# A change to a kernel

A Trainium2 kernel in raw Bass. Each change is traced through the code before it is run; then its result is given, and at the end why.

## The inputs

From the reference program:

~~~python
kernel_name = 'mk_flamingo_gated_d4_seqx_r4_3864b2'
~~~

The reference program's inputs, by name, type and shape:

~~~text
x: float32 [8, 256, 512]
ctx_2048: float32 [8, 256, 512]
g_xattn: float32 [4]
g_ffn: float32 [4]
L0_xattn_w: float32 [512]
L0_xattn_u: float32 [512]
L0_ffn_w_gate_up: float32 [2816, 512]
L0_ffn_w_down: float32 [512, 1408]
L0_ffn_norm_weight: float32 [512]
L1_xattn_Wq: float32 [512, 512]
L1_xattn_Wg: float32 [512, 512]
L1_xattn_bg: float32 [512]
L1_xattn_Wkv: float32 [1024, 512]
L1_xattn_Wo: float32 [512, 512]
L1_ffn_ln_gamma: float32 [512]
L1_ffn_ln_beta: float32 [512]
L1_ffn_spline_bases: float32 [64, 8, 16]
L1_ffn_spline_slopes: float32 [64, 8, 16]
L1_ffn_output_scale: float32 [64]
L2_xattn_time_decay: float32 [512]
L2_xattn_time_first: float32 [512]
L2_ffn_router_w: float32 [8, 512]
L2_ffn_down_w: float32 [8, 16, 512]
L2_ffn_up_w: float32 [8, 512, 16]
L3_xattn_decay: float32 []
L3_xattn_W_in: float32 [512, 512]
L3_xattn_b_in: float32 [512]
L3_xattn_W_out: float32 [512, 512]
L3_xattn_b_out: float32 [512]
L3_xattn_gamma: float32 [512]
L3_xattn_beta: float32 [512]
L3_ffn_Wq: float32 [512, 512]
L3_ffn_keys: float32 [4, 128, 2, 64]
L3_ffn_e_down: float32 [4096, 512]
L3_ffn_e_up: float32 [4096, 512]
~~~

## The kernel

This version passes the check below. Parts that the changes do not touch are left out, as marked.

~~~python
from contextlib import ExitStack
import concourse.bass as bass
from concourse import mybir
ALU = mybir.AluOpType
ACT = mybir.ActivationFunctionType
F32 = mybir.dt.float32
BF16 = mybir.dt.bfloat16
F32R = mybir.dt.float32r
U32 = mybir.dt.uint32
AX = mybir.AxisListType
P = 128
B, T, D = 8, 256, 512
N = B * T
# ... lines 14 to 34 left out
    def sem(self, name):
        s = self.ctx.enter_context(self.nc.semaphore(f"{self.name}_{name}"))
        self.sems.append(s)
        return s
# ... lines 39 to 88 left out
def wkv_phase(nc, R, A, name, gate, w_name, u_name, KV=None, rows_dram=None):
    ph = Phase(nc, name)
    first = KV is not None
    X, ident, tg, stats = R["X"], R["ident"], R["tg"], R["stats"]
    HD = 32
    SHIFT, CAP = 20.0, 62.0
    GT = NT // 4 if first else NT
    NG = NT // GT
    m, var, rstd, root, w1, w2, nm = (ph.sb(n, [P, NT]) for n in ("m", "var", "rstd", "root", "w1", "w2", "nm"))
    w, u, a, eu, kb, lam, ntg = (ph.sb(n, [P, DC]) for n in ("w", "u", "a", "eu", "kb", "lam", "ntg"))
    V = [ph.sb(f"V{k}", [P, DC, T]) for k in range(3)]
    xn = [ph.sb(f"xn{h}", [P, TB, D]) for h in range(2)]
    ek = [ph.sb(f"ek{h}", [P, DC, T]) for h in range(2)]
    ev, p, q, den, s, r, y = (ph.sb(n, [P, DC, T]) for n in ("ev", "p", "q", "den", "s", "r", "y"))
    KS = 1 if first else 2
    k_ps = [ph.ps(f"k_ps{h}", [P, DC, T]) for h in range(KS)]
    y_ps = [ph.ps(f"y_ps{j}", [P, DC, P]) for j in range(TB)]
    wu_in, v_in = ph.sem("wu_in"), [ph.sem(f"v_in{k}") for k in range(3)]
    step, var_ready, lnv_ready, rooted, nm_ready = (ph.sem(n) for n in ("step", "var", "lnv", "rooted", "nm"))
    made, w_min, w_ready, u_ready, edge = (ph.sem(n) for n in ("made", "w_min", "w_ready", "u_ready", "edge"))
    xn_ready, turned, ek_ready, ev_ready, q_ready, p_ready = (ph.sem(n) for n in ("xn", "turned", "ek", "ev", "q", "p"))
    den_ready, s_ready, p0_ready, ln_ready, r_ready = (ph.sem(n) for n in ("den", "s", "p0", "ln", "r"))
    t_ready, m_ready, y_ready, yT_ready, x_ready = (ph.sem(n) for n in ("t", "mr", "y", "yT", "x"))
    if first:
        g = ph.sb("g", [P, 8])
        W, LT, tio = ph.sb("W", [P, DC, 2 * D]), ph.sb("LT", [P, DC, T]), ph.sb("tio", [P, T])
        kc = ph.sb("kc", [P, DC, T])
        E = [ph.sb(f"E{h}", [P, DC, T]) for h in range(2)]
        se = [ph.sb(f"se{j}", [P, D]) for j in range(2)]
        sk = [[ph.sb(f"sk{h}{j}", [P, D]) for j in range(2)] for h in range(2)]
        sv = [[ph.sb(f"sv{h}{j}", [P, DC, 2, P]) for j in range(2)] for h in range(2)]
# ... lines 120 to 127 stand in the diff
        EB = A["L3_ffn_e_down"].shape[0]
        EU = EB // B
        ed, eo = [ph.sb(f"ed{k}", [P, DC, P]) for k in range(2)], [ph.sb(f"eo{k}", [P, DC, P]) for k in range(2)]
        e_ps = [ph.ps(f"e_ps{k}", [P, DC, P]) for k in range(2)]
        ed_in, eo_out = [ph.sem(f"ed_in{k}") for k in range(2)], [ph.sem(f"eo_out{k}") for k in range(2)]
        e_turned, eo_ready = ph.sem("e_turned"), ph.sem("eo_ready")
    block = ph.start()
    @block.sync
    def _(sp):
        ctxT = A["ctxT"].rearrange("(c p) n -> p c n", p=P)
        def load_v(b):
            sp.dma_start(V[b % 3][:, :, :], ctxT[:, :, b * T:(b + 1) * T]).then_inc(v_in[b % 3], 16)
# ... lines 140 to 159 stand in the diff
        if first:
            load_x(2)
            load_x(3)
        for b in range(3, B):
            sp.wait_ge(s_ready, b - 2)
            sp.wait_ge(p0_ready, b - 2)
            if first:
                sp.wait_ge(vp_ready, 2 * (b - 2))
            load_v(b)
    @block.tensor
    def _(pe):
        def turn(b):
            pe.wait_ge(xn_ready, b + 1)
            if b >= KS:
                pe.wait_ge(kc_ready if first else ek_ready, b + 1 - KS)
            for c in range(DC):
                for j in range(TB):
                    last = pe.transpose(k_ps[b % KS][:, c, j * P:(j + 1) * P], xn[b % 2][:, j, c * P:(c + 1) * P], ident[:, :])
            last.then_inc(turned, 1)
        def turn_back(b):
            pe.wait_ge(y_ready, b + 1)
            for j in range(TB):
                if b:
                    pe.wait_ge(x_ready, TB * (b - 1) + j + 1)
                for c in range(DC):
                    last = pe.transpose(y_ps[j][:, c, :], y[:, c, j * P:(j + 1) * P], ident[:, :])
                last.then_inc(yT_ready, 1)
        def project_k(b, j):
            if j == 0:
                pe.wait_ge(v_in[b % 3], 16 * (b // 3 + 1))
            if b:
                pe.wait_ge(sk_ready, 2 * (b - 1) + j + 1)
            for c in range(DC):
                last = pe.matmul(kp_ps[j][:, :], lhsT=V[b % 3][:, c, j * P:(j + 1) * P], rhs=W[:, c, 0:D],
                                 start=(c == 0), stop=(c == DC - 1))
            last.then_inc(kp_ready, 1)
        def project_v(b, j):
            if 2 * b + j:
                pe.wait_ge(sv_ready, 2 * b + j)
            for c in range(DC):
                last = pe.matmul(vp_ps[:, :], lhsT=V[b % 3][:, c, j * P:(j + 1) * P], rhs=W[:, c, D:2 * D],
                                 start=(c == 0), stop=(c == DC - 1))
            last.then_inc(vp_ready, 1)
        def add_up(b, k):
            pe.wait_ge(sk_ready, 2 * b + 2)
            pe.wait_ge(sv_ready, 2 * b + 2)
            if 2 * b + k:
                pe.wait_ge(KV_ready, 2 * b + k)
            for g_ in range(2):
                for j in range(2):
                    n = 2 * k + g_
                    last = pe.matmul(s_ps[:, g_, :, :], lhsT=sk[b % 2][j][:, n * P:(n + 1) * P], rhs=sv[b % 2][j][:, n, :, :],
                                     start=(j == 0), stop=(j == 1))
            last.then_inc(S_ready, 1)
        def turn_rows(e):
            k = e % 2
            pe.wait_ge(ed_in[k], 16 * (e // 2 + 1))
            if e >= 2:
                pe.wait_ge(eo_ready, e - 1)
            for c in range(DC):
# ... lines 220 to 252 stand in the diff
            add_up(B - 1, 0)
        turn_back(B - 1)
        if first:
            add_up(B - 1, 1)
    @block.scalar
    def _(act):
        def roots(k):
            sl = slice(k * GT, (k + 1) * GT)
            act.wait_ge(var_ready, k + 1)
            act.activation(root[:, sl], var[:, sl], ACT.Ln).then_inc(lnv_ready, 1)
            act.wait_ge(lnv_ready, k + 1)
            act.activation(rstd[:, sl], root[:, sl], ACT.Exp, scale=-0.5).then_inc(rooted, 1)
        def normalise(b):
            if b % (GT // TB) == 0:
                act.wait_ge(nm_ready, b // (GT // TB) + 1)
            if b >= 2:
                act.wait_ge(turned, b - 1)
            for j in range(TB):
                t = TB * b + j
                last = act.activation(xn[b % 2][:, j, :], X[:, t, :], ACT.Identity, bias=nm[:, t:t + 1], scale=rstd[:, t:t + 1])
            last.then_inc(xn_ready, 1)
        def weigh(b):
            h = b % 2
            if b >= 2:
# ... lines 277 to 280 left out
            if first:
                act.wait_ge(kc_ready, b + 1)
                act.activation(ek[h][:, :, :], kc[:, :, :], ACT.Exp, bias=kb[:, 0:1]).then_inc(ek_ready, 1)
                act.wait_ge(kb_ready, b + 1)
                act.activation(E[h][:, :, :], E[h][:, :, :], ACT.Exp, bias=kb[:, 0:1]).then_inc(E_ready, 1)
# ... lines 286 to 302 left out
        def keep_rows(e):
            k = e % 2
            act.wait_ge(e_turned, e + 1)
            if e >= 2:
                act.wait_ge(eo_out[k], 16 * (e // 2))
            act.activation(eo[k][:, :, :], e_ps[k][:, :, :], ACT.Copy).then_inc(eo_ready, 1)
        def context_k(b, j):
            act.wait_ge(kp_ready, 2 * b + j + 1)
            if b:
                act.wait_ge(sk_ready, 2 * b + j - 1)
            act.activation(se[j][:, :], kp_ps[j][:, :], ACT.Relu, scale=-1.0).then_inc(sr_ready, 1)
            act.wait_ge(sr_ready, 2 * b + j + 1)
            act.activation(se[j][:, :], se[j][:, :], ACT.Exp, scale=-1.0).then_inc(se_ready, 1)
        def context_v(b, j):
            act.wait_ge(vp_ready, 2 * b + j + 1)
            if b >= 2:
                act.wait_ge(S_ready, 2 * (b - 1))
            act.activation(sv[b % 2][j][:, :, 0, :], vp_ps[:, :].rearrange("p (g e) -> p g e", g=DC), ACT.Copy).then_inc(sv_ready, 1)
        def keep(b, k):
            act.wait_ge(S_ready, 2 * b + k + 1)
            for n in range(P // HD):
                d = slice(n * HD, (n + 1) * HD)
                last = act.activation(KV[d, 4 * b + 2 * k:4 * b + 2 * k + 2, :].rearrange("p a (b n) -> p a b n", b=2)[:, :, :, d],
                                      s_ps[d, :, :, d], ACT.Copy)
            last.then_inc(KV_ready, 1)
        if first:
# ... lines 329 to 361 stand in the diff
                for e in range(EU * i, EU * i + 2):
                    keep_rows(e)
# ... lines 364 to 379 stand in the diff
    @block.gpsimd
    def _(pool):
        if first:
            pool.memset(ident[:, :], 0.0).then_inc(zeroed, 1)
            pool.iota(tio[:, :], pattern=[[1, T]], base=0, channel_multiplier=0, allow_small_or_imprecise_dtypes=True).then_inc(edge, 1)
            pool.wait_ge(zeroed, 1)
            pool.affine_select(out=ident[:, :], in_=ident[:, :], compare_op=ALU.not_equal, fill=1.0, base=0,
                               pattern=[[-1, P]], channel_multiplier=1).then_inc(zeroed, 1)
            pool.memset(R["ones"][:, :], 1.0)
            pool.memset(R["magic"][:, 0:1], MAGIC)
            pool.memset(R["magic"][:, 1:2], -MAGIC)
# ... lines 391 to 398 stand in the diff
                    pool.wait_ge(e_turned, e - 1)
                pool.dma_start(ed[e % 2][:, :, :], A["L3_ffn_e_down"][e]).then_inc(ed_in[e % 2], 16)
            for e in range(2):
                load(e)
            for e in range(EB):
                pool.wait_ge(eo_ready, e + 1)
                pool.dma_start(rows_dram[e * P:(e + 1) * P, :], eo[e % 2][:, :, :].rearrange("p c k -> p (c k)")).then_inc(eo_out[e % 2], 16)
                if e + 2 < EB:
                    load(e + 2)
            for k in range(2):
                pool.wait_ge(eo_out[k], 16 * (EB // 2))
    @block.vector
    def _(dve):
        def row_group(k, n):
            sl = slice(k * GT, (k + 1) * GT)
            if first:
                dve.wait_ge(x_in[k], 16)
                for t in range(k * GT, (k + 1) * GT):
                    last = dve.bn_stats(stats[:, t, :], X[:, t, :])
                last.then_inc(step, 1)
                n += 1
                dve.wait_ge(step, n)
            n = row_chain(dve, stats[:, sl, :], m[:, sl], var[:, sl], w1[:, sl], w2[:, sl], step, n)
            dve.wait_ge(step, n)
            dve.sem_inc(var_ready, 1)
            dve.wait_ge(rooted, k + 1)
            dve.tensor_tensor(w1[:, sl], rstd[:, sl], rstd[:, sl], ALU.mult).then_inc(step, 1)
            dve.wait_ge(step, n + 1)
            dve.scalar_tensor_tensor(w1[:, sl], w1[:, sl], -0.5, var[:, sl], ALU.mult, ALU.mult).then_inc(step, 1)
            dve.wait_ge(step, n + 2)
            dve.scalar_tensor_tensor(rstd[:, sl], w1[:, sl], 1.5, rstd[:, sl], ALU.add, ALU.mult).then_inc(step, 1)
            dve.wait_ge(step, n + 3)
            dve.scalar_tensor_tensor(nm[:, sl], m[:, sl], -1.0, rstd[:, sl], ALU.mult, ALU.mult).then_inc(nm_ready, 1)
            return n + 3
        def make_keys(b):
            h = b % 2
            dve.wait_ge(turned, b + 1)
            if b:
                dve.wait_ge(ek_ready, b)
                dve.wait_ge(kb_ready, b)
            dve.tensor_tensor(kc[:, :, :], k_ps[0][:, :, :], LT[:, :, :], ALU.add).then_inc(kc_ready, 1)
            dve.wait_ge(kc_ready, b + 1)
            if b >= 2:
                dve.wait_ge(s_ready, b - 1)
            for c in range(DC):
                last = dve.tensor_scalar(E[h][:, c, :], kc[:, c, :], u[:, c:c + 1], CAP, ALU.add, ALU.min)
            last.then_inc(kb_ready, 1)
# ... lines 446 to 466 left out
        def ratio(b):
# ... lines 468 to 471 left out
            if first:
                dve.wait_ge(E_ready, b + 1)
                dve.tensor_tensor(den[:, :, :], E[h][:, :, :], q[:, :, :], ALU.add).then_inc(den_ready, 1)
                dve.wait_ge(den_ready, b + 1)
                dve.tensor_tensor(E[h][:, :, :], E[h][:, :, :], V[b % 3][:, :, :], ALU.mult).then_inc(EV_ready, 1)
# ... lines 477 to 484 left out
            if first:
                dve.wait_ge(EV_ready, b + 1)
                dve.tensor_tensor(s[:, :, :], E[h][:, :, :], p[:, :, :], ALU.add).then_inc(s_ready, 1)
# ... lines 488 to 494 left out
            dve.wait_ge(s_ready, b + 1)
            if b:
                dve.wait_ge(yT_ready, TB * b)
            dve.tensor_tensor(y[:, :, :], s[:, :, :], r[:, :, :], ALU.mult).then_inc(m_ready, 1)
            dve.wait_ge(t_ready, b + 1)
            dve.wait_ge(m_ready, b + 1)
            dve.scalar_tensor_tensor(y[:, :, :], den[:, :, :], -2.0, y[:, :, :], ALU.add, ALU.mult).then_inc(y_ready, 1)
        def add_to_x(b):
            for j in range(TB):
                t = TB * b + j
                dve.wait_ge(yT_ready, t + 1)
                dve.scalar_tensor_tensor(X[:, t, :], y_ps[j][:, :, :].rearrange("p c n -> p (c n)"),
                                         ntg[:, 0:1], X[:, t, :], ALU.mult, ALU.add).then_inc(x_ready, 1)
            for j in range(TB):
                t = TB * b + j
                dve.wait_ge(x_ready, t + 1)
                dve.bn_stats(stats[:, t, :], X[:, t, :])
        def context(b, j):
            n = 2 * b + j
            dve.wait_ge(se_ready, n + 1)
            if b >= 2:
                dve.wait_ge(S_ready, 2 * (b - 1))
            dve.scalar_tensor_tensor(sk[b % 2][j][:, :], kp_ps[j][:, :], 0.0, se[j][:, :], ALU.max, ALU.add).then_inc(sk_ready, 1)
        dve.memset(q[:, :, 0:1], 1.0).then_inc(edge, 1)
# ... lines 519 to 524 stand in the diff
            dve.tensor_scalar(w[:, :], w[:, :], 0.0, None, ALU.min).then_inc(w_min, 1)
            dve.tensor_tensor(u[:, :], u[:, :], lam[:, :], ALU.add).then_inc(step, 1)
            dve.wait_ge(edge, 2)
# ... lines 528 to 538 stand in the diff
            dve.tensor_scalar(kb[:, :], u[:, :], SHIFT + 19.0, 83.0, ALU.max, ALU.min).then_inc(made, 1)
            dve.wait_ge(made, 1)
            dve.tensor_scalar(kb[:, :], kb[:, :], -1.0, 19.0, ALU.mult, ALU.add).then_inc(u_ready, 1)
# ... lines 542 to 547 stand in the diff
            if first and i + 1 < B:
                make_keys(i + 1)
            sums(i)
            if first:
                context(i, 0)
            ratio(i)
# ... lines 554 to 560 stand in the diff
                value(i + 1)
            invert(i)
        add_to_x(B - 1)
    ph.end()
def ternary_phase(nc, R, A, wgu_q, wd_q, unit):
    ph = Phase(nc, "ternary")
    F = A["L0_ffn_w_downT"].shape[0]
    FC = F // P
    wgu, wd = ph.sb("wgu", [P, DC, 2 * F]), ph.sb("wd", [P, FC, D])
    junk = ph.sb("junk", [P, 2 * F], BF16)
    sums, tot, scale = ph.sb("sums", [P, DC + 1]), ph.sb("tot", [P, 2]), ph.sb("scale", [P, 2])
    s_ps = ph.ps("s_ps", [P, DC + 1])
    wgu_in, wd_in = [ph.sem(f"wgu_in{c}") for c in range(DC)], ph.sem("wd_in")
    summed, d_summed, added, step = ph.sem("summed"), ph.sem("d_summed"), ph.sem("added"), ph.sem("step")
    scaled, clipped, rounded, done = ph.sem("scaled"), ph.sem("clipped"), ph.sem("rounded"), ph.sem("done")
    block = ph.start()
    wd1, wd1_q = wd[:, :, :].rearrange("p f n -> p (f n)"), wd_q[:, :, :].rearrange("p f n -> p (f n)")
    parts = [(wgu[:, c, :], wgu_q[:, c, :], 0) for c in range(DC)]
    parts += [(wd1[:, k:k + 2 * F], wd1_q[:, k:k + 2 * F], 1) for k in range(0, FC * D, 2 * F)]
    own = 3
    @block.sync
    def _(sp):
        for c in range(DC):
            sp.dma_start(wgu[:, c, :], A["L0_ffn_w_gate_upT"][c * P:(c + 1) * P, :]).then_inc(wgu_in[c], 16)
# ... lines 585 to 626 left out
def bitnet_phase(nc, R, A, wgu_q, wd_q, unit, gate):
    ph = Phase(nc, "L0f")
    X, identb, tg, stats, magic = R["X"], R["identb"], R["tg"], R["stats"], R["magic"]
    F = wd_q.shape[1] * P
    FC = F // P
    CH = [(j, min(512, F - j)) for j in range(0, F, 512)]
# ... lines 633 to 645 left out
    nw_in, step, asked, rooted = ph.sem("nw_in"), ph.sem("step"), ph.sem("asked"), ph.sem("rooted")
# ... lines 647 to 666 left out
    def _(pe):
        def turn(n, h):
            pe.wait_ge(xq_ready, n + 3)
            pe.wait_ge(xqT_ready, n + 2)
            for c in range(DC):
                last = pe.transpose(x_ps[:, c, :], xq[h][:, c * P:(c + 1) * P], identb[:, :])
            last.then_inc(x_turned, 1)
# ... lines 674 to 698 left out
        def one(n, h):
# ... lines 700 to 703 left out
            if within(n, 3):
                turn(n + 3, 1 - h)
            down(n, h)
        turn(0, 0)
        turn(1, 1)
        for j in range(NCH):
            up(0, 0, j)
        turn(2, 0)
# ... lines 712 to 767 left out
    def _(dve):
# ... lines 769 to 783 left out
        dve.tensor_scalar(unit[:, 2:3], unit[:, 1:2], tg[:, gate:gate + 1], None, ALU.mult).then_inc(step, 1)
        dve.wait_ge(step, n + 2)
        dve.wait_ge(nw_in, 16)
        def at(a, n, k=None):
# ... lines 788 to 859 left out
def linear_attention_phase(nc, R, A, KV, gate):
    ph = Phase(nc, "L1x")
    X, ident, tg, stats = R["X"], R["ident"], R["tg"], R["stats"]
    NP = B // 2
# ... lines 864 to 873 left out
    w_in, step, asked, rooted = ph.sem("w_in"), ph.sem("step"), ph.sem("asked"), ph.sem("rooted")
# ... lines 875 to 885 left out
    def _(pool):
        with pool.Fori(0, NP) as i:
            for h in range(2):
                pool.wait_ge(nd_ready, before(i, h))
                pool.tensor_copy(kv[h][:, :, :, :].rearrange("p g a n -> p g (a n)"),
                                 KV[:, bass.ds((2 * i + h) * DC, DC), :]).then_inc(kv_ready, 1)
    @block.tensor
    def _(pe):
        def turn(i, h):
            pe.wait_ge(xn_ready, here(i, h))
            for j in range(TB):
                for c in range(DC):
                    last = pe.transpose(t_ps[j][:, c, :], xn[h][:, j, c * P:(c + 1) * P], ident[:, :])
            last.then_inc(x_turned, 1)
# ... lines 900 to 929 left out
        def unit(now, prev, nxt):
            project(*now)
            if nxt:
                if prev:
                    pe.wait_ge(x_ready, here(*prev) - 1)
                turn(*nxt)
# ... lines 936 to 941 left out
        turn(0, 0)
# ... lines 943 to 985 left out
    def _(dve):
# ... lines 987 to 992 left out
        def normalise(i, h):
            dve.wait_ge(x_turned, before(i, h))
            for j in range(TB):
                t = (2 * i + h) * TB + j
                last = dve.tensor_scalar(xn[h][:, j, :], X[:, t, :], m[:, bass.ds(t, 1)], rstd[:, bass.ds(t, 1)],
                                         ALU.subtract, ALU.mult)
            last.then_inc(xn_ready, 1)
        def out(i, h):
            dve.wait_ge(o_ready, here(i, h))
            for j in range(TB):
                t = (2 * i + h) * TB + j
                last = dve.scalar_tensor_tensor(X[:, t, :], t_ps[j][:, :, :].rearrange("p c n -> p (c n)"),
                                                tg[:, gate:gate + 1], X[:, t, :], ALU.mult, ALU.add)
# ... lines 1006 to 1011 left out
        def unit(now, prev, nxt):
            i, h = now
            if nxt:
                normalise(*nxt)
# ... lines 1016 to 1028 left out
        normalise(0, 0)
# ... lines 1030 to 1036 left out
def linker(eng, sem, at=0):
# ... lines 1038 to 1044 left out
def spline_phase(nc, R, A, gate, mean):
    ph = Phase(nc, "L1f")
    X, ident, ones, tg, stats = R["X"], R["ident"], R["ones"], R["tg"], R["stats"]
# ... lines 1048 to 1071 left out
    step, chain, asked, rooted = ph.sem("step"), ph.sem("chain"), ph.sem("asked"), ph.sem("rooted")
# ... lines 1073 to 1082 left out
    wsel, bi = ph.sb("wsel", [P, NT, B]), ph.sb("bi", [P, DC])
    s8, sT, mT = ph.sb("s8", [B, D]), ph.sb("sT", [P, DC, B]), ph.sb("mT", [P, DC, B])
    c_ps = ph.ps("c_ps", [P, 2, DC, B])
    c_in, w_in, b_in, d_in = [ph.sem(f"c_in{k}") for k in range(2)], ph.sem("w_in"), ph.sem("b_in"), ph.sem("d_in")
    kept, wsel_made, summed, copied, turned, turned_back, mixed, mixed_back, proj = (
        ph.sem(n) for n in ("kept", "wsel", "summed", "copied", "turned", "turned_back", "mixed", "mixed_back", "proj"))
# ... lines 1089 to 1130 left out
    def _(pe):
# ... lines 1132 to 1156 left out
        for t in range(NT):
            if t % (NT // 2) == 0:
                pe.wait_ge(c_in[t // (NT // 2)], 16)
            last = pe.matmul(s_ps[0:B, :], lhsT=wsel[:, t, :], rhs=C[:, t, :], start=(t == 0), stop=(t == NT - 1))
        last.then_inc(summed, 1)
        pe.wait_ge(copied, 1)
        for c in range(DC):
            last = pe.transpose(c_ps[:, 0, c, :], s8[:, c * P:(c + 1) * P], ident[0:B, 0:B])
# ... lines 1165 to 1172 left out
        for c in range(DC):
            last = pe.matmul(s_ps[0:B, :], lhsT=mT[:, c, :], rhs=Wo[:, c, :], start=(c == 0), stop=(c == DC - 1))
        last.then_inc(proj, 1)
    @block.scalar
    def _(act):
# ... lines 1178 to 1198 left out
        act.activation(s8[:, :], s_ps[0:B, :], ACT.Copy).then_inc(copied, 1)
# ... lines 1200 to 1205 left out
        act.activation(mean[:, :], s_ps[0:B, :], ACT.Copy)
    @block.vector
    def _(dve):
# ... lines 1209 to 1220 left out
        link(dve.tensor_scalar(keep[:, :], r1[:, :], tg[:, gate:gate + 1], 1.0, ALU.mult, ALU.add))
        link(dve.tensor_tensor(shift[:, :], m[:, :], r1[:, :], ALU.mult))
        link(dve.tensor_scalar(shift[:, :], shift[:, :], tg[:, gate:gate + 1], -1.0, ALU.mult, ALU.mult))
# ... lines 1224 to 1233 left out
        def normalise(i):
            for h in range(2):
                t = 2 * i + h
                dve.scalar_tensor_tensor(XF[:, t, :], X[:, t, :], m[:, bass.ds(t, 1)], gamma[:, :],
                                         ALU.subtract, ALU.mult).then_inc(xg_ready, 1)
            for h in range(2):
                t = 2 * i + h
                dve.wait_ge(xg_ready, here(i, h))
                dve.scalar_tensor_tensor(XF[:, t, :], XF[:, t, :], r2[:, bass.ds(t, 1)], beta[:, :],
                                         ALU.mult, ALU.add).then_inc(xb_ready, 1)
# ... lines 1244 to 1247 left out
        normalise(0)
        with dve.Fori(0, NP - 1) as i:
            normalise(i + 1)
# ... lines 1251 to 1296 left out
        for b in range(B):
# ... lines 1298 to 1323 left out
        dve.tensor_scalar(DL[:, :, :], DL[:, :, :], tg[:, gate:gate + 1], None, ALU.mult).then_inc(dl_made, 1)
# ... lines 1325 to 1335 left out
def experts_phase(nc, R, A, gate):
    ph = Phase(nc, "L2f")
    X, ident, tg, stats = R["X"], R["ident"], R["tg"], R["stats"]
    E, I = 8, 16
    EI = E * I
# ... lines 1341 to 1343 left out
    W, up = ph.sb("W", [P, DC, EI + E]), ph.sb("up", [P, D])
    H, LG = ph.sb("H", [P, NT, EI]), ph.sb("LG", [P, NT, E])
    MX, WT, FI, K1, MK, RM = ph.sb("MX", [P, NT]), ph.sb("WT", [P, NT, E]), ph.sb("FI", [P, E]), ph.sb("K1", [P, NT, E]), ph.sb("MK", [P, NT, E]), ph.sb("RM", [P, NT, E])
# ... lines 1347 to 1350 left out
    h_ps = [ph.ps(f"h_ps{h}", [P, EI + E]) for h in range(2)]
    a_ps = [ph.ps(f"a_ps{h}", [P, P]) for h in range(2)]
    o_ps = [ph.ps(f"o_ps{h}", [P, D]) for h in range(2)]
    w_in, step, chain, asked, rooted, iota_made = (ph.sem(n) for n in ("w_in", "step", "chain", "asked", "rooted", "iota"))
# ... lines 1355 to 1359 left out
    def _(sp):
        sp.dma_start(W[:, :, 0:EI], A["L2_ffn_downT"].rearrange("(c p) n -> p c n", p=P)).then_inc(w_in, 16)
        sp.dma_start(W[:, :, EI:EI + E], A["L2_ffn_routerT"].rearrange("(c p) n -> p c n", p=P)).then_inc(w_in, 16)
        sp.dma_start(up[:, :], A["L2_ffn_up"]).then_inc(w_in, 16)
    @block.gpsimd
    def _(pool):
        pool.iota(FI[:, :], pattern=[[-1, E]], base=E, channel_multiplier=0, allow_small_or_imprecise_dtypes=True).then_inc(iota_made, 1)
    @block.tensor
    def _(pe):
        pe.wait_ge(w_in, 48)
        def turn(i):
            for h in range(2):
                pe.wait_ge(xn_ready, here(i, h))
                pe.wait_ge(xT_ready, before(i, h))
                for c in range(DC):
                    last = pe.transpose(t_ps[h][:, c, :], xn[h][:, c * P:(c + 1) * P], ident[:, :])
                last.then_inc(turned, 1)
        def down(i):
            for h in range(2):
# ... lines 1379 to 1381 left out
                for c in range(DC):
                    last = pe.matmul(h_ps[h][:, :], lhsT=xT[h][:, c, :], rhs=W[:, c, :], start=(c == 0), stop=(c == DC - 1))
# ... lines 1384 to 1394 left out
        turn(0)
        with pe.Fori(0, NP - 1) as i:
            turn(i + 1)
# ... lines 1398 to 1405 left out
    def _(act):
        act.wait_ge(asked, 1)
        act.activation(root[:, :], var[:, :], ACT.Sqrt).then_inc(rooted, 1)
        act.activation(w3[:, :], tg[:, 0:1], ACT.Silu)
# ... lines 1410 to 1413 left out
        def keep_hidden(i, h):
            act.wait_ge(h_ready, here(i, h))
            act.activation(H[:, 2 * i + h, :], h_ps[h][:, 0:EI], ACT.Silu).then_inc(H_ready, 1)
            act.activation(LG[:, 2 * i + h, :], h_ps[h][:, EI:EI + E], ACT.Copy).then_inc(LG_ready, 1)
# ... lines 1418 to 1433 left out
    def _(dve):
# ... lines 1435 to 1448 left out
        dve.tensor_tensor(LG[:, :, :], LG[:, :, :], MX[:, :].unsqueeze(2).to_broadcast([P, NT, E]), ALU.subtract).then_inc(ex_asked, 1)
# ... lines 1450 to 1452 left out
        link(dve.tensor_tensor(WT[:, :, :], LG[:, :, :], MX[:, :].unsqueeze(2).to_broadcast([P, NT, E]), ALU.mult))
        link(dve.tensor_copy(RM[:, :, :], WT[:, :, :]))
        dve.wait_ge(iota_made, 1)
        for k in range(2):
            link(dve.tensor_reduce(MX[:, :], RM[:, :, :], AX.X, ALU.max))
            link(dve.tensor_tensor(K1[:, :, :], RM[:, :, :], MX[:, :].unsqueeze(2).to_broadcast([P, NT, E]), ALU.is_equal))
            link(dve.tensor_tensor(K1[:, :, :], K1[:, :, :], FI[:, :].unsqueeze(1).to_broadcast([P, NT, E]), ALU.mult))
            link(dve.tensor_reduce(MX[:, :], K1[:, :, :], AX.X, ALU.max))
            link(dve.tensor_tensor(K1[:, :, :], K1[:, :, :], MX[:, :].unsqueeze(2).to_broadcast([P, NT, E]), ALU.is_equal))
# ... lines 1462 to 1468 left out
        def weigh(i):
            for h in range(2):
                t = 2 * i + h
                dve.wait_ge(a_turned, before(i, h))
                dve.tensor_tensor(a[h][:, :].rearrange("p (e k) -> p e k", k=I),
                                  H[:, bass.ds(t, 1), :].rearrange("p t (e k) -> p (t e) k", k=I),
                                  WT[:, bass.ds(t, 1), :].rearrange("p a b -> p (a b)").unsqueeze(2).to_broadcast([P, E, I]),
                                  ALU.mult).then_inc(a_ready, 1)
        def add_to_x(i):
            for h in range(2):
                t = 2 * i + h
                dve.wait_ge(o_ready, here(i, h))
                dve.scalar_tensor_tensor(X[:, t, :], o_ps[h][:, :], tg[:, gate:gate + 1], X[:, t, :], ALU.mult, ALU.add).then_inc(x_ready, 1)
# ... lines 1482 to 1491 left out
def decay_phase(nc, R, A, gate, mean):
    ph = Phase(nc, "L3x")
    X, tg, stats = R["X"], R["tg"], R["stats"]
# ... lines 1495 to 1498 left out
    sel = ph.sb("sel", [B, B, P])
    gamma, beta, bo = ph.sb("gamma", [P, D]), ph.sb("beta", [P, D]), ph.sb("bo", [B, D])
    pr, SB = ph.sb("pr", [B, D]), ph.sb("SB", [P, B, D])
# ... lines 1502 to 1504 left out
    step, asked, rooted, sel_made = (ph.sem(n) for n in ("step", "asked", "rooted", "sel"))
# ... lines 1506 to 1510 left out
    def _(sp):
        sp.dma_start(bo[:, :], A["L3_xattn_b_out"].partition_broadcast(B)).then_inc(bo_in, 16)
# ... lines 1513 to 1515 left out
    def _(pool):
        pool.memset(sel[:, :, :], 0.0).then_inc(sel_made, 1)
        pool.wait_ge(sel_made, 1)
        pool.affine_select(out=sel[:, :, :], in_=sel[:, :, :], compare_op=ALU.not_equal, fill=1.0, base=0,
                           pattern=[[-1, B], [0, P]], channel_multiplier=1).then_inc(sel_made, 1)
# ... lines 1521 to 1526 left out
    def _(pe):
        pe.wait_ge(proj_back, 1)
        pe.wait_ge(sel_made, 2)
        for b in range(B):
# ... lines 1531 to 1533 left out
    def _(act):
        for n in range(2):
            act.wait_ge(asked, n + 1)
            act.activation(root[:, :], var[:, :], ACT.Sqrt).then_inc(rooted, 1)
            if n == 0:
                for b in range(B):
# ... lines 1540 to 1542 left out
    def _(dve):
# ... lines 1544 to 1551 left out
        dve.tensor_scalar(gamma[:, :], gamma[:, :], tg[:, gate:gate + 1], None, ALU.mult).then_inc(row_made, 1)
        dve.tensor_scalar(beta[:, :], beta[:, :], tg[:, gate:gate + 1], None, ALU.mult).then_inc(row_made, 1)
# ... lines 1554 to 1584 left out
def route_phase(nc, R, A, name, xT_dram, first, second, idx, wts, stat, gate):
    ph = Phase(nc, name)
# ... lines 1587 to 1591 left out
    NQ, TG = 3, NT - 4
    tg = R["tg"]
# ... lines 1594 to 1599 left out
    best, at = two("best", [P, 2 * HD, KB]), two("at", [P, 2 * HD, KB], U32)
    sums, fin, pk = two("sums", [P, HD, KB, KB]), two("fin", [P, HD, KB]), two("pk", [P, HD, KB], U32)
    I, FW, PK = ph.sb("I", [P, 2, 2, S]), ph.sb("FW", [P, NT, S]), ph.sb("PK", [P, NT, S])
# ... lines 1603 to 1610 left out
    w_in, k_in, zeroed, io_made = ph.sem("w_in"), ph.sem("k_in"), ph.sem("zeroed"), ph.sem("io")
    step, chain, asked, rooted, xT_out, found, masked, keys_kept = ph.sem("step"), ph.sem("chain"), ph.sem("asked"), ph.sem("rooted"), ph.sem("xT_out"), ph.sem("found"), ph.sem("masked"), ph.sem("keys_kept")
# ... lines 1613 to 1616 left out
    def _(sp):
        sp.dma_start(Wq[:, :, :], A["L3_ffn_Wq"].rearrange("(c p) n -> p c n", p=P)).then_inc(w_in, 16)
        sp.wait_ge(zeroed, 1)
# ... lines 1620 to 1622 left out
        for q in range(NQ):
            sp.wait_ge(xT_ready, 4 * q + 6)
            sp.dma_start(xT_dram[q], xT[:, :, q * 4 * P:(q + 1) * 4 * P]).then_inc(xT_out, 16)
        sp.wait_ge(xT_out, 16 * NQ)
    @block.gpsimd
    def _(pool):
        pool.memset(Kd[:, :, :], 0.0).then_inc(zeroed, 1)
        for k, v in enumerate((-(KB - 1) / 2, KB * MAGIC, -KB * MAGIC)):
            pool.memset(near[:, k:k + 1], v).then_inc(zeroed, 1)
        pool.wait_ge(zeroed, 4)
# ... lines 1633 to 1695 left out
    def _(dve):
# ... lines 1697 to 1701 left out
        def normalise(t, h):
            dve.tensor_scalar(xn[h][:, :], X[:, t, :], m[:, bass.ds(t, 1)], rstd[:, bass.ds(t, 1)],
                              ALU.subtract, ALU.mult).then_inc(xn_ready, 1)
# ... lines 1705 to 1711 left out
        def choose(i, masks, more):
            for h in range(2):
                if more:
# ... lines 1715 to 1717 left out
                    normalise(2 * i + 2 + h, h)
# ... lines 1719 to 1758 left out
        for h in range(2):
            normalise(h, h)
# ... lines 1761 to 1778 left out
        link(dve.tensor_scalar(wts[:, :], FW[:, TG:NT, :].rearrange("p t s -> p (t s)"), tg[:, gate:gate + 1], None, ALU.mult))
# ... lines 1780 to 1786 left out
def retrieve_phase(nc, R, A, name, xT_dram, rows_dram, first, second, idx, wts, stat, gate, out):
    ph = Phase(nc, name)
    X, tg = R["X"], R["tg"]
    NQ, CH = 3, 512
    TG, S, SG, LAG, ND = NT - 4, 32, 8, 12, 6
    NU = 4 * S
    EB = A["L3_ffn_e_down"].shape[0]
# ... lines 1794 to 1800 left out
    ed, edh, edl = ph.sb("ed", [P, DC, P]), two("edh", [P, DC, P], F32R), two("edl", [P, DC, P], F32R)
    eu, euh, eul = ph.sb("eu", [P, D]), two("euh", [P, D], F32R), two("eul", [P, D], F32R)
    at, ath, atl = two("at", [P, CH]), two("ath", [P, CH], F32R), two("atl", [P, CH], F32R)
    oh2, oh1 = two("oh2", [P, GR, P]), two("oh1", [P, GR, P])
    one = ph.sb("one", [P, 1])
    xs = ph.sb("xs", [P, 4, D])
    far, minus = ph.sb("far", [P, GR, P]), ph.sb("minus", [P, NQ * EB * GR])
    gd, gu = [ph.sb(f"gd{k}", [P, D]) for k in range(ND)], [ph.sb(f"gu{k}", [P, D]) for k in range(ND)]
    hid, act_hid, coef = (ph.sb(n, [P, NU]) for n in ("hid", "act_hid", "coef"))
    io, zero = ph.sb("io", [P, P]), ph.sb("zero", [P, P], BF16)
    h_ps = [ph.ps(f"h_ps{h}", [P, CH]) for h in range(2)]
    g_ps = [ph.ps(f"g_ps{h}", [P, GR, P]) for h in range(2)]
    o_ps = [ph.ps(f"o_ps{a}", [P, D]) for a in range(4)]
    io_made, zeroed = ph.sem("io"), ph.sem("zeroed")
    ed_in, eu_in, xc_in = ph.sem("ed_in"), ph.sem("eu_in"), ph.sem("xc_in")
    xh_ready, xl_ready = ph.sem("xh"), ph.sem("xl")
    edh_ready, edl_ready, euh_ready, eul_ready = (ph.pair_sem(n) for n in ("edh", "edl", "euh", "eul"))
    h_ready, sl_ready, at_ready, ath_ready, atl_ready, used = (ph.pair_sem(n) for n in ("h", "sl", "at", "ath", "atl", "used"))
    oh_ready, g_ready, G_ready = (ph.pair_sem(n) for n in ("oh", "g", "G"))
    minus_ready, far_ready, oh1_ready = ph.sem("minus"), ph.sem("far"), ph.sem("oh1")
    gd_in, gu_in = [ph.sem(f"gd_in{k}") for k in range(ND)], [ph.sem(f"gu_in{k}") for k in range(ND)]
    xs_ready, dotted, hid_ready, coef_ready, added = (ph.sem(n) for n in ("xs", "dotted", "hid", "coef", "added"))
    summed, y_ready, stored = ph.sem("summed"), ph.sem("y"), ph.sem("stored")
    pairs_in = {}
# ... lines 1825 to 1831 stand in the diff
    @block.sync
    def _(sp):
        def load_down(n):
            sp.wait_ge(edl_ready, n + 2)
            sp.dma_start(ed[:, :, :], A["L3_ffn_e_down"][bass.ds(n % EB, 1)].rearrange("e p c k -> p (e c) k")).then_inc(ed_in, 16)
        def load_up(n):
            sp.wait_ge(eul_ready, n + 2)
            sp.dma_start(eu[:, :], A["L3_ffn_e_up"][bass.ds(n % EB, 1)].rearrange("e p c -> p (e c)")).then_inc(eu_in, 16)
        load_up(0)
        load_down(0)
        load_down(1)
        with sp.Fori(2, NQ * EB) as n:
            load_down(n)
            load_up(n - 1)
        load_up(NQ * EB - 1)
    @block.gpsimd
    def _(pool):
        def gather(table, buf, sem, used, j):
            if j >= ND:
                pool.wait_ge(used, j - ND + 1)
            pool.indirect_dma_start(buf[j % ND][:, :], None, table, bass.IndirectOffsetOnAxis(ap=idx[:, j:j + 1], axis=0)).then_inc(sem[j % ND], 16)
        pool.dma_start(xc[:, :, :], xT_dram[0]).then_inc(xc_in, 16)
        pool.iota(io[:, :], pattern=[[1, P]], base=0, channel_multiplier=0, allow_small_or_imprecise_dtypes=True).then_inc(io_made, 1)
        pool.memset(zero[:, :], 0.0).then_inc(zeroed, 1)
# ... lines 1856 to 1860 left out
        for q in range(NQ):
            for k in range(NP):
                if k == 1 and q < NQ - 1:
# ... lines 1864 to 1875 left out
        pool.wait_ge(y_ready, 4 * NQ)
        pool.dma_start(out[(NQ - 1) * CH:NQ * CH, :].rearrange("(a p) c -> p a c", p=P), X[:, 4 * NQ - 4:4 * NQ, :]).then_inc(stored, 16)
        pool.wait_ge(stored, 16 * (NQ + 1))
    @block.tensor
    def _(pe):
# ... lines 1881 to 1916 left out
        pe.wait_ge(zeroed, 1)
# ... lines 1918 to 1920 left out
        for q in range(NQ):
# ... lines 1922 to 1924 left out
            add_up(q * EB, q < NQ - 1, q > 0)
            with pe.Fori(1, NP) as k:
                hidden(q * EB + 2 * k)
                add_up(q * EB + 2 * k, q < NQ - 1)
            end()
    @block.scalar
    def _(act):
# ... lines 1932 to 1971 left out
        def turn(q, k, more):
            n = q * EB + 2 * k
            silu(n, 0)
            if more:
                down_high(n + 2, 0)
            high(n, 0)
            hidden_units(q, k)
            up_high(n + 1, 1)
            silu(n + 1, 1)
            high(n + 1, 1)
            build = q < NQ - 2 or q == NQ - 2 and k < NP - 1
            if q < NQ - 1:
                keep(n + EB, q + 1, k, 0)
            if more:
                down_high(n + 3, 1)
            if build:
                one_hot(n + EB + 2, 0)
            if q < NQ - 1:
                keep(n + 1 + EB, q + 1, k, 1)
            if more:
                up_high(n + 2, 0)
            if build:
                one_hot(n + EB + 3, 1)
        act.wait_ge(zeroed, 1)
# ... lines 1996 to 2000 left out
        for q in range(NQ):
# ... lines 2002 to 2009 left out
            for k in range(NP):
                turn(q, k, q < NQ - 1 or k < NP - 1)
    @block.vector
    def _(dve):
# ... lines 2014 to 2063 left out
        def turn(q, k, more, ahead):
            n = q * EB + 2 * k
            js = pairs_in[q, k]
            weight(n, q, k, 0)
            if ahead:
                down_low(n + 2, 0)
            low(n, 0)
            up_low(n + 1, 1)
            weight(n + 1, q, k, 1)
            gathered(js[:1])
            low(n + 1, 1)
            if more:
                one_hots(n + EB + 2, 0, False)
            if ahead:
                down_low(n + 3, 1)
            gathered(js[1:2])
            if more:
                one_hots(n + EB + 3, 1, False)
            if ahead:
                up_low(n + 2, 0)
            gathered(js[2:])
        dve.tensor_scalar(minus[:, :], first[:, 1, 0:NQ * EB * GR], -1.0, None, ALU.mult).then_inc(minus_ready, 1)
# ... lines 2086 to 2097 left out
        for q in range(NQ):
            dve.wait_ge(G_ready, (q + 1) * EB + 2)
            for k in range(NP):
                turn(q, k, q < NQ - 2 or q == NQ - 2 and k < NP - 1, q < NQ - 1 or k < NP - 1)
            if q < NQ - 1:
                split_x(q + 1)
            dve.wait_ge(summed, q + 1)
            for a in range(4):
                dve.scalar_tensor_tensor(X[:, 4 * q + a, :], o_ps[a][:, :], tg[:, gate:gate + 1], X[:, 4 * q + a, :],
                                         ALU.mult, ALU.add).then_inc(y_ready, 1)
    ph.end()
def build(nc, A, out):
    with ExitStack() as ctx:
        def sb(name, shape, dt=F32):
            return ctx.enter_context(nc.sbuf_tensor(name, shape, dt))
        R = {"ident": sb("ident", [P, P]), "identb": sb("identb", [P, P], BF16), "ones": sb("ones", [P, P]),
             "tg": sb("tg", [P, 8]), "stats": sb("stats", [P, NT, 6]), "magic": sb("magic", [P, 2])}
# ... lines 2115 to 2119 left out
        first = R["spare"][:, :, :, :].rearrange("p c a k -> p (c a k)").rearrange("p (a s) -> p a s", a=2)
        with nc.sbuf_tensor("X", [P, NT, D], F32) as X, nc.sbuf_tensor("mean", [B, D], F32) as mean:
            R["X"] = X
            with nc.sbuf_tensor("KV", [P, B * DC, 2 * P], F32) as KV:
                wkv_phase(nc, R, A, "L0x", 0, "L0_xattn_w", "L0_xattn_u", KV)
                with nc.sbuf_tensor("wgu_q", [P, DC, 2 * F], BF16) as wgu_q, nc.sbuf_tensor("wd_q", [P, F // P, D], BF16) as wd_q, \
                        nc.sbuf_tensor("unit", [P, 3], F32) as unit:
                    ternary_phase(nc, R, A, wgu_q, wd_q, unit)
                    bitnet_phase(nc, R, A, wgu_q, wd_q, unit, 4)
                linear_attention_phase(nc, R, A, KV, 1)
# ... lines 2130 to 2135 left out
def kernel(**inputs):
# ... lines 2137 to 2143 left out
    laid = {
# ... lines 2145 to 2150 left out
        "L1_xattn_WkvT": turned("L1_xattn_Wkv", 2 * D), "L1_xattn_WoT": turned("L1_xattn_Wo", D),
# ... lines 2152 to 2167 left out
    arrays, A = {}, {}
# ... lines 2169 to 2171 left out
        A[name] = nc.dram_tensor(f"in_{name}", a.shape, mybir.dt.from_np(a.dtype), kind="ExternalInput").ap()
# ... lines 2173 to 2175 left out
    return r.results[0]["out"].reshape(B, T, D)
~~~

## The check

Each version is built for the chip and then run in the instruction-level simulator with its race detector on. The run must end, and the outputs must be finite and agree with the reference within bounds. A version can fail by a data race, a semaphore race, a deadlock, NaN or inf, wrong values, a read of memory that it has not written, or a refusal by the build. The simulator fills memory that was never written with NaN and refuses most reads of bytes that still belong to an earlier tile.

## Change 1, to the kernel above

~~~diff
--- before.py
+++ after.py
@@ -120,8 +120,8 @@
         kp_ps, vp_ps = [ph.ps(f"kp_ps{j}", [P, D]) for j in range(2)], ph.ps("vp_ps", [P, D])
         s_ps = ph.ps("s_ps", [P, 2, 2, P])
         x_in, g_in, W_in = [ph.sem(f"x_in{k}") for k in range(NG)], ph.sem("g_in"), [ph.sem(f"W_in{k}") for k in range(2)]
-        zeroed, gated, filled, kc_ready, kb_ready, E_ready, EV_ready = (
-            ph.sem(n) for n in ("zeroed", "gated", "filled", "kc", "kb_c", "E", "EV"))
+        zeroed, KV_zero, gated, filled, kc_ready, kb_ready, E_ready, EV_ready = (
+            ph.sem(n) for n in ("zeroed", "KV_zero", "gated", "filled", "kc", "kb_c", "E", "EV"))
         kp_ready, vp_ready, sr_ready, se_ready, sk_ready, sv_ready, S_ready, KV_ready = (
             ph.sem(n) for n in ("kp", "vp", "sr", "se", "sk", "sv", "S", "KV"))
     else:
@@ -140,20 +140,22 @@
         def load_x(k):
             sp.dma_start(X[:, k * GT:(k + 1) * GT, :],
                          A["x"].rearrange("(t p) c -> p t c", p=P)[:, k * GT:(k + 1) * GT, :]).then_inc(x_in[k], 16)
+        def load_w(k):
+            sp.dma_start(W[:, :, k * D:(k + 1) * D],
+                         A["L1_xattn_WkvT"].rearrange("(c p) n -> p c n", p=P)[:, :, k * D:(k + 1) * D]).then_inc(W_in[k], 16)
         if first:
+            load_x(0)
             sp.dma_start(g[:, 0:4], A["g_xattn"].partition_broadcast(P)).then_inc(g_in, 16)
             sp.dma_start(g[:, 4:8], A["g_ffn"].partition_broadcast(P)).then_inc(g_in, 16)
+        load_v(0)
+        if first:
+            load_w(0)
         sp.dma_start(w[:, :], A[w_name].rearrange("(c p) -> p c", p=P),
                      allow_slow_non_contiguous=True).then_inc(wu_in, 16)
         sp.dma_start(u[:, :], A[u_name].rearrange("(c p) -> p c", p=P),
                      allow_slow_non_contiguous=True).then_inc(wu_in, 16)
         if first:
-            load_x(0)
-        load_v(0)
-        if first:
-            for k in range(2):
-                sp.dma_start(W[:, :, k * D:(k + 1) * D],
-                             A["L1_xattn_WkvT"].rearrange("(c p) n -> p c n", p=P)[:, :, k * D:(k + 1) * D]).then_inc(W_in[k], 16)
+            load_w(1)
             load_x(1)
         load_v(1)
         load_v(2)
@@ -220,33 +222,37 @@
                 last = pe.transpose(e_ps[k][:, c, :], ed[k][:, c, :], ident[:, :])
             last.then_inc(e_turned, 1)
         if first:
+            pe.wait_ge(W_in[0], 16)
+            project_k(0, 0)
             pe.wait_ge(zeroed, 2)
-        turn(0)
-        if not first:
+            turn(0)
+            pe.wait_ge(W_in[1], 16)
+            project_v(0, 0)
+            turn(1)
+        else:
+            turn(0)
             turn(1)
         for i in range(B):
             if first:
-                if i == 0:
-                    pe.wait_ge(W_in[0], 16)
-                project_k(i, 0)
-                if i == 0:
-                    turn(1)
-                    pe.wait_ge(W_in[1], 16)
-                    pe.wait_ge(filled, 4)
-            if i:
-                turn_back(i - 1)
-            if first:
-                project_v(i, 0)
-            if i + 2 < B:
-                turn(i + 2)
-            if first:
+                if i:
+                    project_k(i, 0)
+                    turn_back(i - 1)
+                    project_v(i, 0)
                 project_k(i, 1)
                 if i:
                     add_up(i - 1, 0)
+                if i + 2 < B:
+                    turn(i + 2)
+                if not i:
+                    pe.wait_ge(filled, 4)
                 project_v(i, 1)
                 if i:
                     add_up(i - 1, 1)
             else:
+                if i:
+                    turn_back(i - 1)
+                if i + 2 < B:
+                    turn(i + 2)
                 for e in range(EU * i, EU * (i + 1)):
                     turn_rows(e)
         if first:
@@ -329,33 +335,34 @@
             act.wait_ge(g_in, 32)
             act.activation(tg[:, :], g[:, :], ACT.Tanh).then_inc(gated, 1)
         act.preload_act_table_set("natural_log_exp_and_others")
-        act.wait_ge(wu_in, 32)
         if first:
+            roots(0)
+            normalise(0)
+            normalise(1)
             act.wait_ge(w_min, 1)
             act.activation(a[:, :], w[:, :], ACT.Exp).then_inc(w_ready, 1)
         else:
+            act.wait_ge(wu_in, 32)
             act.activation(w[:, :], w[:, :], ACT.Exp).then_inc(w_min, 1)
             act.wait_ge(w_min, 1)
             act.activation(a[:, :], w[:, :], ACT.Exp, scale=-1.0).then_inc(w_ready, 1)
             act.wait_ge(u_ready, 2)
             act.activation(eu[:, :], u[:, :], ACT.Exp).then_inc(w_ready, 1)
-        roots(0)
-        normalise(0)
-        normalise(1)
+            roots(0)
+            normalise(0)
+            normalise(1)
         act.wait_ge(made, 1)
         act.wait_ge(u_ready, 2)
-        if first:
-            act.wait_ge(zeroed, 4)
         first_column(0)
         weigh(0)
+        if first:
+            roots(1)
+            act.wait_ge(KV_zero, 2)
         for i in range(B):
             if i + 1 < B:
                 weigh(i + 1)
             if first:
                 context_k(i, 0)
-                context_v(i, 0)
-                if i + 1 < NG:
-                    roots(i + 1)
             if i + 2 < B:
                 normalise(i + 2)
             if not first:
@@ -364,16 +371,19 @@
             invert(i)
             if i + 1 < B:
                 first_column(i + 1)
-            if not first:
-                for e in range(EU * i + 2, EU * (i + 1)):
-                    keep_rows(e)
             if first:
+                if 1 < i + 1 < NG:
+                    roots(i + 1)
+                context_v(i, 0)
                 context_k(i, 1)
                 if i:
                     keep(i - 1, 0)
                 context_v(i, 1)
                 if i:
                     keep(i - 1, 1)
+            else:
+                for e in range(EU * i + 2, EU * (i + 1)):
+                    keep_rows(e)
         if first:
             for k in range(2):
                 keep(B - 1, k)
@@ -391,8 +401,6 @@
             for h in range(2):
                 for j in range(2):
                     pool.memset(sv[h][j][:, :, 1, :], 1.0).then_inc(filled, 1)
-            for k in range(2):
-                pool.memset(KV[:, k * 16:(k + 1) * 16, :], 0.0).then_inc(zeroed, 1)
         else:
             def load(e):
                 if e >= 2:
@@ -519,6 +527,9 @@
         at = 0
         if first:
             dve.memset(kb[:, :], -SHIFT).then_inc(u_ready, 2)
+            for k in range(2):
+                dve.memset(KV[:, k * 16:(k + 1) * 16, :], 0.0).then_inc(KV_zero, 1)
+            at = row_group(0, at)
             dve.wait_ge(wu_in, 32)
             dve.tensor_scalar(lam[:, :], w[:, :], 0.0, None, ALU.max).then_inc(made, 1)
             dve.wait_ge(made, 1)
@@ -528,11 +539,10 @@
             for c in range(DC):
                 last = dve.tensor_scalar(LT[:, c, :], tio[:, :], lam[:, c:c + 1], -1.0, ALU.mult, ALU.mult)
             last.then_inc(step, 1)
-            dve.wait_ge(gated, 1)
-            dve.tensor_scalar(ntg[:, 0:1], tg[:, gate:gate + 1], -1.0, None, ALU.mult).then_inc(step, 1)
             dve.wait_ge(zeroed, 2)
             dve.tensor_copy(R["identb"][:, :], ident[:, :])
-            at = row_group(0, at + 3)
+            at += 2
+            dve.wait_ge(step, at)
             make_keys(0)
         else:
             dve.wait_ge(wu_in, 32)
@@ -542,6 +552,11 @@
             dve.tensor_scalar(u[:, :], u[:, :], 83.0, None, ALU.min).then_inc(u_ready, 1)
             dve.tensor_scalar(ntg[:, 0:1], tg[:, gate:gate + 1], -1.0, None, ALU.mult).then_inc(step, 1)
             at = row_group(0, 1)
+        if first:
+            at = row_group(1, at)
+            dve.wait_ge(gated, 1)
+            dve.tensor_scalar(ntg[:, 0:1], tg[:, gate:gate + 1], -1.0, None, ALU.mult).then_inc(step, 1)
+            at += 1
         dve.wait_ge(w_ready, 1 if first else 2)
         value(0)
         for i in range(B):
@@ -554,7 +569,7 @@
             if i:
                 add_to_x(i - 1)
             if first:
-                if i + 1 < NG:
+                if 1 < i + 1 < NG:
                     at = row_group(i + 1, at)
                 context(i, 1)
             if i + 1 < B:
@@ -1825,7 +1840,7 @@
     u = 0
     for q in range(NQ):
         for k in range(NP):
-            c = 4 if q == NQ - 1 else 2 + k % 2
+            c = 3
             pairs_in[q, k] = range(u, min(u + c, NU + LAG))
             u = min(u + c, NU + LAG)
     block = ph.start()
~~~

### Trace

1. The diff, hunk by hunk.
- Names: new semaphore `KV_zero`.
- Sync: `load_x(0)` goes first, then g, `load_v(0)`, W half 0, w, u, W half 1, `load_x(1)`. Touches `x_in`, `g_in`, `v_in`, `W_in`, `wu_in`.
- Tensor: `project_k(0, 0)`, `project_v(0, 0)` and `turn(1)` move ahead of the loop; inside it `turn(i + 2)` comes after `add_up(i - 1, 0)`, and the `filled` wait comes before `project_v(0, 1)`. Touches k_ps, kp_ps, vp_ps, s_ps.
- Scalar: `roots(0)` and two `normalise` calls precede the `w_min` wait; `wu_in` and `zeroed, 4` waits go; `roots(1)` and a `KV_zero` wait follow `weigh(0)`; `context_v(i, 0)` and later `roots` follow `first_column(i + 1)`.
- Pool: the KV memsets go.
- Vector: KV memsets arrive; `row_group(0, at)` comes before the decay set-up; `row_group(1, at)` and `ntg` come before `value(0)`; the in-loop group starts at 2.
- Retrieve: `c = 3` in `pairs_in`.

2. KV zeroing. Do the two memsets cover KV? KV is [P, 32, 256]; slices 0:16 and 16:32 cover it, and fp32 into SBUF is legal on Vector. `KV_zero` reaches 2. The only printed writer afterwards in this phase is `keep` on Scalar, first run at i = 1, behind `act.wait_ge(KV_zero, 2)`. `zeroed` now ends at 2 from the ident memset and affine_select; the one wait for 4 is removed in the same change. The remaining printed waits in this phase ask for 1 or 2.

3. Vector `step` counts. `at = 0`; `row_group(0, 0)` makes `step` 1 with the last bn_stats, goes through row_chain and returns n + 3 after three waited increments; nm increments `nm_ready` instead. Then `u + lam` and LT add two: `at += 2` and `dve.wait_ge(step, at)`. `make_keys(0)` reads LT and u after that wait. lam is closed by `made`. The old hunk lines 528 to 538 are all printed, so no unseen increment stands there. `row_group(1, at)` then starts from the exact value; ntg adds one, `at += 1`, and `row_group(2, at)` at i = 1 starts from it.

4. Is `ntg` read with no wait after its write? `add_to_x(0)` at i = 1 comes before `row_group(2, at)`, so no printed wait on `step` stands between. The Trainium skill's VectorE page warns that same-engine order does not make a read-after-write safe without a semaphore or an intervening operation. But at i = 0 `ratio` adds into den with `.then_inc(den_ready, 1)` and then does `dve.wait_ge(den_ready, b + 1)`. That add follows ntg in the strict FIFO, so its completion stands behind ntg's, and `add_to_x(0)` is issued after the wait. Closed by that line.

5. Scalar operands without `wu_in`. `a = Exp(w)` waits `w_min`, which Vector increments after `dve.wait_ge(wu_in, 32)`. kb as a bias waits `u_ready, 2`. `made, 1` is also behind wu_in. tg is written before the preload, and ntg waits `gated`.

6. Start-up cycle check.
- Vector: `row_group(0)` needs x_in[0] and `rooted` 1. Scalar's `roots(0)` waits `var_ready` 1 and its own `lnv_ready` 1. It ends with nm_ready 1.
- Scalar: normalise 0 and 1 (both under nm_ready 1, GT // TB = 2) give xn_ready 2, then it waits `w_min`, which Vector reaches with wu_in.
- Tensor: W_in[0], v_in[0], `project_k(0, 0)`, zeroed 2, `turn(0)` → turned 1, `project_v(0, 0)`, then `turn(1)` waits kc_ready 1.
- Vector: `make_keys(0)` waits turned 1, gives kc_ready 1 and kb_ready 1; then `row_group(1)` waits rooted 2.
- Scalar: `first_column(0)`, `weigh(0)` on kc_ready 1 and kb_ready 1, then `roots(1)`. No printed wait of these depends on Vector after `row_group(1)`. `first_column` is left out; it still stands before `weigh(0)`.
- DMA: nothing on sync waits before load_v(3), so all first loads are issued.

7. Trip i = 0. Vector `make_keys(1)`: turned 2 from `turn(1)`. Scalar: `weigh(1)` on kc_ready 2, `context_k(0, 0)` on kp_ready 1, `normalise(2)` on nm_ready 2, given by `row_group(1)`. Tensor: `project_k(0, 1)`, `turn(2)` on xn_ready 3 and kc_ready 2, filled 4, `project_v(0, 1)` on sv_ready 1. Does that last wait close a cycle? `context_v(0, 0)` comes after Scalar's `invert(0)` and `first_column(1)`, then `context_k(0, 1)` gives se_ready 2 to Vector's `context(0, 1)`. The order first_column, context_k(·, 1) is the old one; `context_v(0, 0)` adds only vp_ready 1, already met before the loop. No cycle.

8. Middle trip i = 3. Tensor: `project_k(3, 0)` on sk 5, `turn_back(2)` on y_ready 3, `project_v(3, 0)` on sv 6, `project_k(3, 1)` on sk 6, `add_up(2, 0)` on sk 6, sv 6, KV_ready 4, `turn(5)` on xn 6 and kc 5, `project_v(3, 1)` on sv 7, `add_up(2, 1)` on KV_ready 5. Scalar: `context_v(3, 0)` on vp 7 and S_ready 4, `context_k(3, 1)` on kp 8, `keep(2, 0)` on S_ready 5, `context_v(3, 1)` on vp 8, `keep(2, 1)` on S_ready 6. Each producer stands earlier: KV_ready 5 comes from `keep(2, 0)`, before the vp 8 wait, and vp 8 precedes `add_up(2, 1)`. The last trip, i = 7, skips turn and normalise and is followed by `add_up(7, 0)`, `turn_back(7)`, `add_up(7, 1)` as before.

9. Moved `roots`. At i = 1 and 2 Vector's `row_group(i + 1)` waits rooted i + 2 after `ratio(i)` and `add_to_x(i - 1)`. Scalar now reaches it after `invert(i)` and `first_column(i + 1)`. Could first_column wait for something beyond row_group? The next Vector item, `context(i, 1)`, needs `context_k(i, 1)`, which followed first_column in the passing order, so such a wait would already have stopped that version. nm_ready 3 is needed by `normalise(4)` at i = 2, and 4 by `normalise(6)` at i = 4: both given earlier.

10. PSUM and V reuse. k_ps is rewritten by `turn(b)` behind kc_ready b; kp_ps[j] behind sk_ready; vp_ps behind sv_ready. Banks: k_ps 2, y_ps 2, kp_ps 2, vp_ps 1, s_ps 1, eight unchanged. V[0] is reloaded behind vp_ready 2, which `project_v(0, 1)` gives after both project_k. The sv ones are first read by `add_up(0, 0)`, after filled 4.

11. `pairs_in`. Old total 5·NP + 4·NP for even NP, new 9·NP: equal, so coverage of 140 entries is the same. At NP = 16 both end in an empty range, and `js[:1]`, `js[1:2]`, `js[2:]` take any length. Does the 12-entry lag still hold? A group of eight ends at 8g + 7 and is first used at 8g + 12. In threes, 15 falls in turn 5 and 20 in turn 6, only one turn later, where the old counts gave two. In a turn Scalar's `hidden_units(q, k)` precedes `silu(n + 1, 1)`, and Vector's `gathered` follows `weight(n + 1, ...)`, so work handed over one turn later arrives. The bodies of `hidden_units` and `gathered` are left out; printed lines show no cycle.

12. Weighing. No fault is found on printed lines. The riskiest access is `add_to_x(0)` reading `ntg`, closed by `dve.wait_ge(den_ready, b + 1)`; beside it stands the shorter lag in retrieve, decided by unseen bodies, where a deadlock would be the failure. The forecast is a pass.

Verdict before the run: it passes the check (chance of passing: 80 in 100).

### Result

The version passed the check. It also gave the right result on a Trainium2 chip.

## Why change 1 passed

A near version failed with a semaphore race:

~~~text
SemaphoreRace: Pool (I-969) waits for semaphore $137 L0x_zeroed >= 1, which can be met by Pool (I-964) (incremented it to 1) and also by DVE (I-981) (incremented it to 2), DVE (I-982) (incremented it to 3): on hardware the wait may pass after either.
~~~

From that version to this one:

~~~diff
--- before.py
+++ after.py
@@ -121,6 +121,6 @@
         s_ps = ph.ps("s_ps", [P, 2, 2, P])
         x_in, g_in, W_in = [ph.sem(f"x_in{k}") for k in range(NG)], ph.sem("g_in"), [ph.sem(f"W_in{k}") for k in range(2)]
-        zeroed, gated, filled, kc_ready, kb_ready, E_ready, EV_ready = (
-            ph.sem(n) for n in ("zeroed", "gated", "filled", "kc", "kb_c", "E", "EV"))
+        zeroed, KV_zero, gated, filled, kc_ready, kb_ready, E_ready, EV_ready = (
+            ph.sem(n) for n in ("zeroed", "KV_zero", "gated", "filled", "kc", "kb_c", "E", "EV"))
         kp_ready, vp_ready, sr_ready, se_ready, sk_ready, sv_ready, S_ready, KV_ready = (
             ph.sem(n) for n in ("kp", "vp", "sr", "se", "sk", "sv", "S", "KV"))
@@ -358,5 +358,5 @@
         if first:
             roots(1)
-            act.wait_ge(zeroed, 4)
+            act.wait_ge(KV_zero, 2)
         for i in range(B):
             if i + 1 < B:
@@ -529,5 +529,5 @@
             dve.memset(kb[:, :], -SHIFT).then_inc(u_ready, 2)
             for k in range(2):
-                dve.memset(KV[:, k * 16:(k + 1) * 16, :], 0.0).then_inc(zeroed, 1)
+                dve.memset(KV[:, k * 16:(k + 1) * 16, :], 0.0).then_inc(KV_zero, 1)
             at = row_group(0, at)
             dve.wait_ge(wu_in, 32)
~~~

The easiest place to break was the KV zeroing, which moves from Pool to Vector. The line that keeps it right is `dve.memset(KV[:, k * 16:(k + 1) * 16, :], 0.0).then_inc(KV_zero, 1)`, paired with `act.wait_ge(KV_zero, 2)`.

In the near version the same memsets did `.then_inc(zeroed, 1)`. Pool also increments `zeroed` for ident: once in its memset and once in `affine_select`. Between them stands `pool.wait_ge(zeroed, 1)`. Nothing printed orders Vector's memsets after that wait or after Pool's first increment. The message names the pair: Pool (I-969) waits for `zeroed` >= 1, which Pool (I-964) can meet, and so can DVE (I-981) and DVE (I-982).

The rule comes from the message: a wait must not be reachable by increments of another engine that it does not count and that are ordered neither after it nor after the increments it counts. By the code, the waits on `zeroed` at 2 in Tensor and Vector would likely have been open to the same early pass, before ident was built; that consequence is not run.

In the old kernel both the ident work and the KV memsets were on Pool, with the KV memsets after `pool.wait_ge(zeroed, 1)`. With `KV_zero`, only Pool increments `zeroed`, to 2, and only Vector increments `KV_zero`, to 2. The new version passed the simulator, and gave the right result on a chip.

The trace in hindsight. Step 2 comes closest to the deciding point: it counts `zeroed` ending at 2, `KV_zero` reaching 2, and Scalar's wait before `keep`. It does not say why a separate semaphore is needed, namely that Vector must not increment the one Pool waits on. Step 12 ranks `ntg` as riskiest and passes over this.

Steps 6, 7 and 9 lean on the left-out `first_column` and `invert`, step 11 on the left-out `hidden_units` and `gathered`. The result settles the doubts about deadlock there, including the one-turn distance between entries 15 and 20.

To carry over. When work that increments a semaphore moves to another engine, list every wait on that semaphore and check that the moved increments cannot meet a lower wait early; give them their own semaphore if they are ordered neither after that wait nor after the increments it counts.
